# A change to a kernel

A Trainium2 kernel in Tile for eight cores. Each change is traced through the code before it is run; then its result is given, and at the end why.

## The inputs

From the reference program:

~~~python
kernel_name = 'mk_adaln_d1_jaxref_r8_be7687'
~~~

The reference program's inputs, by name, type and shape, before any split over the cores:

~~~text
L0_attn_out: bfloat16 [16, 512, 128]
L0_attn_W_write: bfloat16 [128, 128]
L0_attn_W_read: bfloat16 [128, 128]
L0_attn_decay: bfloat16 [2]
L0_attn_log_alpha: bfloat16 [2]
L0_ffn_router_w: bfloat16 [8, 128]
L0_ffn_w1: bfloat16 [8, 256, 128]
L0_ffn_b1: bfloat16 [8, 256]
L0_ffn_w2: bfloat16 [8, 128, 256]
L0_ffn_b2: bfloat16 [8, 128]
L0_c: bfloat16 [16, 128]
L0_wmod: bfloat16 [128, 768]
~~~

## The kernel

This version passes the check below.

~~~python
import concourse.bass as bass
from concourse import mybir
from concourse.libnrt import PhysicalAddress, logical_to_physical_core_id
from concourse.replica_groups import get_dma_mask_from_physical
ALL = ("core_a", "core_b", "hbm")
BF = mybir.dt.bfloat16
F32 = mybir.dt.float32
ACT = mybir.ActivationFunctionType
ALU = mybir.AluOpType
POOL = mybir.EngineType.Pool
SP = mybir.EngineType.SP
def input_shard_spec():
    return {
        "L0_attn_out": (ALL, None, None),
        "L0_c": (ALL, None),
    }
def _chip(arm):
    base = arm.logical - arm.logical % 8
    phys = [logical_to_physical_core_id(base + r, arm.node_id_4) for r in range(8)]
    return arm.logical % 8, phys
def kernel(tc, ins, outs):
    nc = tc.nc
    out = outs[0]
    x_d = ins["L0_attn_out"]
    groups = [list(range(8))]
    V, A, G_, T = nc.vector, nc.scalar, nc.gpsimd, nc.tensor
    with (
        tc.sbuf_pool(name="const", bufs=1) as cp,
        tc.sbuf_pool(name="work", bufs=2) as wp,
        tc.sbuf_pool(name="hmp", bufs=8) as hp,
        tc.sbuf_pool(name="hsp", bufs=4) as hsp,
        tc.psum_pool(name="acc", bufs=1) as accp,
        tc.psum_pool(name="big", bufs=2) as pp,
        tc.psum_pool(name="mmp", bufs=4) as mp,
        tc.tile_pool(name="dr", bufs=1, space=bass.MemoryType.DRAM) as dp,
    ):
        recv = [dp.tile([7, n, 128], BF, name=f"recv{i}") for i, n in enumerate((512, 256, 256))]
        osb = cp.tile([128, 8, 128], BF, name="osb")
        def ps(name, dt=F32, n=512):
            return pp.tile([128, n], dt, name=name, tag="big")
        def pm(name, dt=F32, n=512):
            return mp.tile([128, n], dt, name=name, tag="mm")
        x = [cp.tile([128, 4, 128], BF, name=f"x{b}") for b in range(2)]
        cst = cp.tile([2, 128], BF, name="cst")
        rwst = cp.tile([8, 128], BF, name="rwst")
        b2st = cp.tile([128, 128], BF, name="b2st")
        b1st = cp.tile([8, 256], BF, name="b1st")
        dec = cp.tile([128, 2], BF, name="dec")
        lal = cp.tile([128, 2], BF, name="lal")
        wmod = cp.tile([128, 768], BF, name="wmod")
        wwr = cp.tile([128, 128], BF, name="wwr")
        wrd = cp.tile([128, 128], BF, name="wrd")
        w1n = cp.tile([128, 8, 2, 128], BF, name="w1n")
        w2n = cp.tile([128, 8, 256], BF, name="w2n")
        w1v = ins["L0_ffn_w1"][:, :, :].rearrange("e (p c) d -> p e c d", c=2)
        w2v = ins["L0_ffn_w2"][:, :, :].rearrange("e h f -> h e f")
        sched = tc.manual_schedule()
        sched.__enter__()
        A.dma_start(out=dec[:], in_=ins["L0_attn_decay"][:].partition_broadcast(128))
        A.dma_start(out=wrd[:], in_=ins["L0_attn_W_read"][:, :])
        A.preload_act_table_set("natural_log_exp_and_others")
        for j in (0, 2):
            nc.sync.dma_start(out=x[0][:, j : j + 2, :], in_=x_d[0, 128 * j : 128 * j + 256, :].rearrange("(j p) d -> p j d", p=128))
        nc.sync.dma_start(out=wmod[:], in_=ins["L0_wmod"][:, :])
        nc.sync.dma_start(out=wwr[:], in_=ins["L0_attn_W_write"][:, :])
        nc.sync.dma_start(out=x[1][:], in_=x_d[1, :, :].rearrange("(j p) d -> p j d", p=128))
        for q in range(2):
            nc.sync.dma_start(out=w1n[:, 4 * q : 4 * q + 4, :, :], in_=w1v[:, 4 * q : 4 * q + 4, :, :])
        for q in range(2):
            nc.sync.dma_start(out=w2n[:, 4 * q : 4 * q + 4, :], in_=w2v[:, 4 * q : 4 * q + 4, :])
        zt = cp.tile([128, 512], BF, name="zt")
        V.memset(zt[:], 0.0)
        ident = cp.tile([128, 128], BF, name="ident")
        V.memset(ident[:], 1.0)
        epsc = cp.tile([128, 1], F32, name="epsc")
        V.memset(epsc[:], 1e-5)
        mhalf = cp.tile([128, 4], F32, name="mhalf")
        V.memset(mhalf[:], -0.5)
        hT = cp.tile([128, 2, 514], BF, name="hT")
        V.memset(hT[:, :, 0:2], 0.0)
        wrT = cp.tile([128, 2, 128], BF, name="wrT")
        V.memset(wrT[:], 0.0)
        V.memset(b2st[:], 0.0)
        upad = [cp.tile([128, 4, 128], BF, name=f"u{b}") for b in range(2)]
        for b in range(2):
            V.memset(upad[b][:], 0.0)
        ones = cp.tile([128, 128], BF, name="ones")
        V.memset(ones[:], 1.0)
        G_.dma_start(out=cst[:], in_=ins["L0_c"][:, :])
        G_.dma_start(out=lal[:], in_=ins["L0_attn_log_alpha"][:].partition_broadcast(128))
        G_.affine_select(out=ident[:], in_=ident[:], compare_op=ALU.is_equal, fill=0.0, base=0,
                         pattern=[[-1, 128]], channel_multiplier=1)
        diff = cp.tile([128, 128], F32, name="diff")
        G_.iota(diff[:], pattern=[[1, 128]], base=-1, channel_multiplier=-1, allow_small_or_imprecise_dtypes=True)
        kcol = cp.tile([128, 1], F32, name="kcol")
        G_.iota(kcol[:], pattern=[[0, 1]], base=127, channel_multiplier=-1, allow_small_or_imprecise_dtypes=True)
        ramp = cp.tile([128, 384], F32, name="ramp")
        G_.iota(ramp[:], pattern=[[1, 384]], base=0, channel_multiplier=0, allow_small_or_imprecise_dtypes=True)
        with tc.collective(replica_groups=groups, shared_outs=[t[:] for t in recv], sems=3) as cc:
            def warm(k, n=512):
                t = pm("warm")
                for _ in range(k):
                    T.matmul(t[:, 0:n], lhsT=zt[:, 0:128], rhs=zt[:, 0:n], start=True, stop=True)
            nmr = [cp.tile([128, 4], F32, name=f"nmr{b}") for b in range(2)]
            def norm_a(b, src, js):
                for j in js:
                    A.activation(xn[0][b][:, j, :], src[:, j, :], ACT.Identity, scale=rs[0][b][:, j : j + 1], bias=nmr[b][:, j : j + 1])
            def nmr_v(b):
                V.scalar_tensor_tensor(out=nmr[b][:], in0=mv[0][b][:, :, 0], scalar=-1.0, in1=rs[0][b][:], op0=ALU.mult, op1=ALU.mult)
            warm(5)
            st = [[cp.tile([128, 4, 6], F32, name=f"st{k}{b}") for b in range(2)] for k in range(2)]
            mv = [[cp.tile([128, 4, 2], F32, name=f"mv{k}{b}") for b in range(2)] for k in range(2)]
            rs = [[cp.tile([128, 4], F32, name=f"rs{k}{b}") for b in range(2)] for k in range(2)]
            xn = [[cp.tile([128, 4, 128], BF, name=f"xn{k}{b}") for b in range(2)] for k in range(2)]
            def bn(k, b, src, js=range(4)):
                for j in js:
                    V.bn_stats(out=st[k][b][:, j, :], in_=src[:, j, :])
            def aggr(k, b):
                for j in range(4):
                    V.bn_aggr(out=mv[k][b][:, j, :], in_=st[k][b][:, j, :])
            def rstd_ln(k, b):
                A.activation(rs[k][b][:], mv[k][b][:, :, 1], ACT.Ln, bias=epsc[:])
            def rstd_exp(k, b):
                A.activation(rs[k][b][:], rs[k][b][:], ACT.Exp, scale=-0.5)
            def rstd_pool(k, b):
                V.tensor_scalar(out=rs[k][b][:], in0=mv[k][b][:, :, 1], scalar1=1e-5, scalar2=None, op0=ALU.add)
                G_.tensor_tensor(out=rs[k][b][:], in0=rs[k][b][:], in1=mhalf[:], op=ALU.pow)
            def norm(k, b, src, js=range(4), eng=V):
                for j in js:
                    eng.tensor_scalar(out=xn[k][b][:, j, :], in0=src[:, j, :], scalar1=mv[k][b][:, j, 0:1],
                                      scalar2=rs[k][b][:, j : j + 1], op0=ALU.subtract, op1=ALU.mult)
            def trans(k, b):
                tp = ps("tp", BF)
                for j in range(4):
                    T.transpose(tp[:, 128 * j : 128 * j + 128], xn[k][b][:, j, :], ident[:])
                return tp
            edec = cp.tile([128, 2], F32, name="edec")
            nlg = cp.tile([128, 2], F32, name="nlg")
            lg = cp.tile([128, 2], F32, name="lg")
            lgc = cp.tile([128, 1], F32, name="lgc")
            cT = cp.tile([128, 2], F32, name="cT")
            sg = cp.tile([128, 2], F32, name="sg")
            sf = cp.tile([128, 2], F32, name="sf")
            sc = cp.tile([128, 2, 2], BF, name="sc")
            mod = cp.tile([128, 6, 2], F32, name="mod")
            opc = cp.tile([128, 6, 2], F32, name="opc")
            sgn = cp.tile([128, 6, 2], F32, name="sgn")
            clp = cp.tile([128, 6, 2], F32, name="clp")
            gat = cp.tile([128, 6, 2], F32, name="gat")
            al = cp.tile([128, 2], F32, name="al")
            M = cp.tile([128, 2, 128], F32, name="M")
            gp = cp.tile([128, 2], F32, name="gp")
            G = cp.tile([128, 3, 128], BF, name="G")
            dga = cp.tile([128, 2, 128], BF, name="dga")
            dgb = cp.tile([128, 2, 128], BF, name="dgb")
            A0 = cp.tile([128, 2, 128], BF, name="A0")
            Wc = cp.tile([128, 2, 2, 128], BF, name="Wc")
            rwT = cp.tile([128, 8], BF, name="rwT")
            b1T = cp.tile([128, 2, 8], F32, name="b1T")
            gbrow = cp.tile([128, 2, 128], F32, name="gbrow")
            W1T = cp.tile([128, 16, 128], BF, name="W1T")
            W2T = cp.tile([128, 16, 128], BF, name="W2T")
            W2G = [cp.tile([128, 16, 128], BF, name=f"W2G{b}") for b in range(2)]
            b2g = [cp.tile([128, 128], BF, name=f"b2g{b}") for b in range(2)]
            CB = cp.tile([128, 8, 1024], BF, name="CB")
            h2T = cp.tile([128, 1024], BF, name="h2T")
            x1 = [accp.tile([128, 4, 128], F32, name=f"x1_{b}") for b in range(2)]
            def evac(eng, o, i):
                if eng is A:
                    A.copy(o, i)
                else:
                    V.tensor_copy(out=o, in_=i)
            def ln1_out(b, tp):
                if b:
                    V.tensor_scalar(out=hT[:, b, 2:514], in0=tp[:], scalar1=opc[:, 1, b : b + 1], scalar2=mod[:, 0, b : b + 1],
                                    op0=ALU.mult, op1=ALU.add)
                    return
                A.activation(hT[:, b, 2:514], tp[:], ACT.Identity, scale=opc[:, 1, b : b + 1], bias=mod[:, 0, b : b + 1])
            def w_src(which, i):
                return w1n[:, i // 2, i % 2, :] if which == 1 else w2n[:, i // 2, i % 2 :: 2]
            def w_T(which, q, t):
                for i in range(8):
                    T.transpose(t[:, 128 * i : 128 * i + 128], w_src(which, 8 * q + i), ident[:])
            def w_ev(which, q, t, eng, half=None):
                dst = (W1T if which == 1 else W2T)[:, 8 * q : 8 * q + 8, :].rearrange("p a b -> p (a b)")
                sl = slice(0, 1024) if half is None else slice(512 * half, 512 * half + 512)
                evac(eng, dst[:, sl], t[:, sl])
            def build_small(alloc, eng):
                sp = alloc("st2", BF, 32)
                T.transpose(sp[:, 0:8], rwst[:], ident[0:8, 0:8])
                for c in range(2):
                    T.transpose(sp[:, 8 + 8 * c : 16 + 8 * c], b1st[:, c::2], ident[0:8, 0:8])
                evac(eng, rwT[:], sp[:, 0:8])
                evac(eng, b1T[:], sp[:, 8:24].rearrange("p (c k) -> p c k", c=2))
            def build_dgb():
                for b in range(2):
                    V.tensor_scalar(out=dgb[:, b, :], in0=ident[:], scalar1=gat[:, 5, b : b + 1], scalar2=None, op0=ALU.mult)
            def gbrow_m(t):
                T.matmul(t[:, 0:256], lhsT=ones[:], rhs=dgb[:].rearrange("p a b -> p (a b)"), start=True, stop=True)
                A.copy(gbrow[:].rearrange("p a b -> p (a b)"), t[:, 0:256])
            def fold_b2(b):
                G_.tensor_tensor(out=b2g[b][:], in0=b2st[:], in1=gbrow[:, b, :], op=ALU.mult)
            def fold_w2(b, q):
                G_.tensor_tensor(out=W2G[b][:, 8 * q : 8 * q + 8, :], in0=W2T[:, 8 * q : 8 * q + 8, :],
                                 in1=gbrow[:, b : b + 1, :].to_broadcast([128, 8, 128]), op=ALU.mult)
            def H(b, n, sh=0):
                return hT[:, b, 2 - sh + 128 * n : 130 - sh + 128 * n]
            hTg, wkg, vv, SM, Pm = {}, {}, {}, {}, {}
            def a_hTg(b, es=range(3)):
                for e in es:
                    t = wp.tile([128, 3 - e, 128], BF, name=f"hTg{e}")
                    G_.tensor_tensor(out=t[:], in0=hT[:, b, 2 + 128 * (e + 1) : 514].rearrange("p (n c) -> p n c", c=128),
                                     in1=G[:, e : e + 1, :].to_broadcast([128, 3 - e, 128]), op=ALU.mult)
                    hTg[b, e] = t
            wkt, ppt = {}, {}
            def a_wc(b, eng):
                evac(eng, Wc[:, b, :, :].rearrange("p h o -> p (h o)"), wct[b])
            wct = {}
            def a_wkm(b):
                wkt[b] = ps("wkp", F32, 384)
                for n in range(3):
                    T.matmul(wkt[b][:, 128 * n : 128 * n + 128], lhsT=H(b, n, 1), rhs=ident[:], start=(n == 0), stop=(n == 2))
            def a_wke(b):
                wkg[b] = wp.tile([128, 3, 2, 64], BF, name="wkg")
                V.tensor_tensor(out=wkg[b][:], in0=wkt[b][:].rearrange("p (n h d) -> p n h d", n=3, h=2),
                                in1=gp[:].unsqueeze(1).unsqueeze(3).to_broadcast([128, 3, 2, 64]), op=ALU.mult)
            vpt = {}
            def a_vm(b, q):
                if q == 0:
                    vv[b] = wp.tile([128, 4, 2, 128], BF, name="vv")
                vpt[b, q] = pm("vps")
                for n in range(2):
                    T.matmul(vpt[b, q][:, 256 * n : 256 * n + 256], lhsT=H(b, 2 * q + n),
                             rhs=Wc[:, b, :, :].rearrange("p h o -> p (h o)"), start=(n == 0), stop=(n == 1))
            def a_ve(b, eng, q):
                evac(eng, vv[b][:, 2 * q : 2 * q + 2, :, :].rearrange("p a h o -> p (a h o)"), vpt[b, q][:])
            spt = {}
            def a_sm(b):
                SM[b] = wp.tile([128, 2, 4, 128], BF, name="SM")
                spt[b] = [pm("sps")[:] for h in range(2)]
                for h in range(2):
                    a_sm1(b, h)
            def a_sm1(b, h):
                if b:
                    if h == 0:
                        SM[b] = wp.tile([128, 2, 4, 128], BF, name="SM")
                        spt[b] = {}
                    spt[b][h] = ps("sps")[:]
                sl = slice(64 * h, 64 * h + 64)
                for n in range(4):
                    T.matmul(spt[b][h][:, 128 * n : 128 * n + 128], lhsT=H(b, n, 1)[sl], rhs=H(b, n)[sl],
                             start=(n == 0), stop=(n == 3))
            def a_se(b):
                for h in range(2):
                    a_se1(b, h)
            def a_se1(b, h):
                    V.tensor_tensor(out=SM[b][:, h, :, :], in0=spt[b][h].rearrange("p (n c) -> p n c", n=4),
                                    in1=M[:, h : h + 1, :].to_broadcast([128, 4, 128]), op=ALU.mult)
            def a_pm(b):
                Pp = ppt[b] = (pm if b else ps)("Pp", F32, 384)
                for n in range(3):
                    for h in range(2):
                        sl = slice(64 * h, 64 * h + 64)
                        T.matmul(Pp[sl, 128 * n : 128 * n + 128], lhsT=wkg[b][:, n, h, :], rhs=vv[b][:, n, h, :],
                                 start=(n == 0), stop=(n == 2))
            def a_pe(b, eng):
                Pm[b] = wp.tile([128, 3, 128], BF, name="Pm")
                evac(eng, Pm[b][:].rearrange("p a b -> p (a b)"), ppt[b][:])
            def a_x1a(b):
                X = x1[b]
                T.matmul(X[:].rearrange("p a b -> p (a b)"), lhsT=ident[:], rhs=x[b][:].rearrange("p a b -> p (a b)"),
                         start=True, stop=False)
                for n in range(4):
                    T.matmul(X[:, n, :], lhsT=H(b, n), rhs=dga[:, b, :], start=False, stop=False)
            def a_x1b(b):
                for h in range(2):
                    for n in range(4):
                        T.matmul(x1[b][:, n, :], lhsT=SM[b][:, h, n, :], rhs=vv[b][:, n, h, :], start=False, stop=False)
            def a_x1c(b):
                for n in range(1, 4):
                    for m in range(n):
                        T.matmul(x1[b][:, n, :], lhsT=hTg[b, n - 1 - m][:, m, :], rhs=Pm[b][:, m, :], start=False,
                                 stop=(n == 3 and m == 2))
            def ln2_out(b, eng, tp):
                o = h2T[:, 512 * b : 512 * b + 512]
                if eng is A:
                    A.activation(o, tp[:], ACT.Identity, scale=opc[:, 4, b : b + 1], bias=mod[:, 3, b : b + 1])
                else:
                    V.tensor_scalar(out=o, in0=tp[:], scalar1=opc[:, 4, b : b + 1], scalar2=mod[:, 3, b : b + 1],
                                    op0=ALU.mult, op1=ALU.add)
            rt = {}
            lpt, upt = {}, {}
            def r_lm(b):
                lp = lpt[b] = ps("lp", F32, 32)[:] if b else wt[:, 480:512]
                for n in range(4):
                    o = 512 * b + 128 * n
                    T.matmul(lp[:, 8 * n : 8 * n + 8], lhsT=h2T[:, o : o + 128], rhs=rwT[:], start=(n == 0), stop=(n == 3))
            def r_top(b):
                lg8 = lpt[b].rearrange("p (n e) -> p n e", n=4)
                mx = wp.tile([128, 4, 8], F32, name="mx")
                for n in range(4):
                    V.max(out=mx[:, n, :], in_=lg8[:, n, :])
                ms = wp.tile([128, 4, 1], F32, name="ms")
                V.tensor_tensor(out=ms[:], in0=mx[:, :, 0:1], in1=mx[:, :, 1:2], op=ALU.add)
                mk = wp.tile([128, 4, 8], F32, name="mk")
                V.tensor_tensor(out=mk[:], in0=lg8, in1=mx[:, :, 1:2].to_broadcast([128, 4, 8]), op=ALU.is_ge)
                z = wp.tile([128, 4, 8], F32, name="z")
                V.scalar_tensor_tensor(out=z[:], in0=ms[:].to_broadcast([128, 4, 8]), scalar=-0.5, in1=lg8,
                                       op0=ALU.mult, op1=ALU.add)
                th = wp.tile([128, 4, 8], F32, name="th")
                rt[b] = th, mk, z, upad[b][:, :, 0:8]
            def r_tanh(b):
                th, mk, z, u = rt[b]
                A.activation(th[:], z[:], ACT.Tanh)
            uT = [cp.tile([128, 512], BF, name=f"uT{b}") for b in range(2)]
            def r_u(b):
                th, mk, z, u = rt[b]
                V.scalar_tensor_tensor(out=u, in0=th[:], scalar=1.0, in1=mk[:], op0=ALU.add, op1=ALU.mult)
            def r_up(b):
                u = rt[b][3]
                up = upt[b] = ps("up")
                for n in range(4):
                    T.matmul(up[:, 128 * n : 128 * n + 128], lhsT=upad[b][:, n, :], rhs=ident[:], start=(n == 0), stop=(n == 3))
            def r_ut(b):
                V.tensor_copy(out=uT[b][:], in_=upt[b][:])
                for e in range(8):
                    nc.sync.dma_start(out=CB[:, e, 512 * b : 512 * b + 512], in_=uT[b][e : e + 1, :].unsqueeze(1).to_broadcast([1, 128, 512]))
            def y_b2(b):
                for n in range(4):
                    T.matmul(x1[b][:, n, :], lhsT=uT[b][:, 128 * n : 128 * n + 128], rhs=b2g[b][:],
                             start=False, stop=False,
                             skip_group_check=True)
            units = [(e, 0, 512) for e in range(8)] + [(e, 512, 512) for e in range(6)]
            units += [(e, t0, 256) for t0 in (512, 768) for e in (6, 7)]
            steps = []
            for k, (e, t0, tn) in enumerate(units):
                steps += [(k, c, 0, tn) for c in range(2)]
            mt, hmt, hst = {}, {}, {}
            def mm1(s):
                k, c, o0, n = steps[s]
                e, t0, tn = units[k]
                mt[s] = pm("mm")
                if 8 <= s < 14:
                    T.matmul(mt[s][:, 0:256], lhsT=zt[:, 0:128], rhs=zt[:, 0:256], start=True, stop=True)
                for o in range(0, n, 512):
                    w = min(512, n - o)
                    T.matmul(mt[s][:, o : o + w], lhsT=W1T[:, 2 * e + c, :], rhs=h2T[:, t0 + o0 + o : t0 + o0 + o + w],
                             start=True, stop=True)
            def gelu(s):
                k, c, o0, n = steps[s]
                e, t0, tn = units[k]
                if k not in hmt:
                    hmt[k] = hp.tile([128, 2, 512], BF, name="hmid")
                A.activation(hmt[k][:, c, o0 : o0 + n], mt.pop(s)[:, 0:n], ACT.Gelu, bias=b1T[:, c, e : e + 1])
            def gate(k, eng=V, cs=(0, 2), ts=None):
                e, t0, tn = units[k]
                if k not in hst:
                    hst[k] = hsp.tile([128, 2, 512], BF, name="hs")
                a, z = cs
                i, j = ts or (0, tn)
                eng.tensor_tensor(out=hst[k][:, a:z, i:j], in0=hmt[k][:, a:z, i:j],
                                  in1=CB[:, e : e + 1, t0 + i : t0 + j].to_broadcast([128, z - a, j - i]), op=ALU.mult)
            def mm2(k, cs=(0, 1), blks=None):
                e, t0, tn = units[k]
                for c in cs:
                    for blk in blks or range(t0 // 128, (t0 + tn) // 128):
                        o = 128 * blk - t0
                        T.matmul(x1[blk // 4][:, blk % 4, :], lhsT=hst[k][:, c, o : o + 128], rhs=W2G[t0 // 512][:, 2 * e + c, :],
                                 start=False, stop=False, skip_group_check=True)
            def send(piece, t0, tn):
                b, o0 = divmod(t0, 512)
                tok = "(j p) d -> p j d"
                src = osb[:, t0 // 128 : (t0 + tn) // 128, :]
                for arm in tc.SwitchCoreId([POOL, SP], n=512):
                    r, phys = _chip(arm)
                    if r == 0:
                        for k in range(t0 // 256, (t0 + tn) // 256):
                            own(k, G_)
                        cc.wait_entry_barrier(synchronizes=[recv[piece][:]])
                        total = sum(get_dma_mask_from_physical(phys[k], phys[0]).bit_count() for k in range(1, 8))
                        cc.wait_inc(cc.sems[piece], total, acquire=[recv[piece][:]])
                        nc.sync.dma_start(out=out[2 + b :: 2, o0 : o0 + tn, :], in_=recv[piece][:])
                    else:
                        dst = PhysicalAddress.from_phys(phys[0])
                        cc.remote_dma(recv[piece][r - 1, :, :].rearrange(tok, p=128), src, remote_sem=cc.sems[piece],
                                      pid=dst.pnc, routing_id=dst.rid,
                                      dma_engine_mask=get_dma_mask_from_physical(phys[r], phys[0]))
            wx = x1[1][:].rearrange("p a b -> p (a b)").bitcast(BF)
            A.activation(edec[:], dec[:], ACT.Exp, scale=-1.0)
            stp = ps("stp", BF, 128)
            T.transpose(stp[:, 0:2], cst[:], ident[0:2, 0:2])
            bn(0, 0, x[0], (0, 1))
            V.tensor_copy(out=cT[:], in_=stp[:, 0:2])
            A.activation(sg[:], cT[:], ACT.Exp, scale=-1.0)
            A.activation(nlg[:], edec[:], ACT.Ln, bias=1.0)
            A.activation(sg[:], sg[:], ACT.Ln, bias=1.0)
            bn(0, 0, x[0], (2, 3))
            G_.tensor_scalar(out=lg[:], in0=nlg[:], scalar1=-1.0, scalar2=None, op0=ALU.mult)
            for h in range(2):
                sl = slice(64 * h, 64 * h + 64)
                G_.tensor_scalar(out=lgc[sl, :], in0=nlg[sl, h : h + 1], scalar1=-1.0, scalar2=None, op0=ALU.mult)
            A.activation(al[:], lal[:], ACT.Exp)
            A.activation(sg[:], sg[:], ACT.Exp, scale=-1.0)
            G_.dma_start(out=rwst[:], in_=ins["L0_ffn_router_w"][:, :])
            G_.dma_start(out=b1st[:], in_=ins["L0_ffn_b1"][:, :])
            G_.dma_start(out=b2st[0:8, :], in_=ins["L0_ffn_b2"][:, :])
            aggr(0, 0)
            A.activation(gp[:, 0:1], kcol[:], ACT.Exp, scale=lg[:, 0:1])
            rstd_ln(0, 0)
            A.activation(gp[:, 1:2], kcol[:], ACT.Exp, scale=lg[:, 1:2])
            rstd_exp(0, 0)
            warm(1)
            wrp = ps("wrp", BF, 128)
            T.transpose(wrp[:], wrd[:], ident[:])
            V.tensor_tensor(out=sc[:, 0, :], in0=cT[:], in1=sg[:], op=ALU.mult)
            V.tensor_tensor(out=sf[:], in0=cT[:], in1=sg[:], op=ALU.mult)
            V.tensor_scalar(out=wrT[0:64, 0, :], in0=wrp[0:64, :], scalar1=al[0:64, 0:1], scalar2=None, op0=ALU.mult)
            V.tensor_tensor(out=sc[:, 1, :], in0=sf[:], in1=sc[:, 0, :], op=ALU.subtract)
            V.tensor_scalar(out=wrT[64:128, 1, :], in0=wrp[64:128, :], scalar1=al[64:128, 1:2], scalar2=None, op0=ALU.mult)
            nmr_v(0)
            warm(4, 256)
            mps = ps("mps", F32, 24)
            for i in range(6):
                T.matmul(mps[:, 4 * i : 4 * i + 4], lhsT=wmod[:, 128 * i : 128 * i + 128],
                         rhs=sc[:].rearrange("p a b -> p (a b)"), start=(i == 0), stop=(i == 5))
            a0p = ps("a0p", F32, 256)
            for h in range(2):
                T.matmul(a0p[:, 128 * h : 128 * h + 128], lhsT=wrT[:, h, :], rhs=wwr[:], start=(h == 0), stop=(h == 1))
            warm(2, 256)
            norm_a(0, x[0], (3,))
            norm(0, 0, x[0], (0,))
            V.tensor_reduce(out=mod[:], in_=mps[:].rearrange("p (i s b) -> p i b s", i=6, s=2),
                            axis=mybir.AxisListType.X, op=ALU.add)
            norm(0, 0, x[0], (1, 2))
            V.scalar_tensor_tensor(out=clp[:], in0=mod[:], scalar=-1.0, in1=mod[:], op0=ALU.mult, op1=ALU.max)
            V.tensor_scalar(out=sgn[:], in0=mod[:], scalar1=0.0, scalar2=0.5, op0=ALU.is_ge, op1=ALU.subtract)
            V.tensor_scalar(out=opc[:], in0=mod[:], scalar1=1.0, scalar2=None, op0=ALU.add)
            V.scalar_tensor_tensor(out=gat[:], in0=clp[:], scalar=0.25, in1=sgn[:], op0=ALU.max, op1=ALU.mult)
            A.activation(G[:].rearrange("p a b -> p (a b)"), ramp[:], ACT.Exp, scale=lgc[:])
            A.copy(A0[:].rearrange("p h d -> p (h d)"), a0p[:])
            tp0 = trans(0, 0)
            for b in range(2):
                V.tensor_scalar(out=dga[:, b, :], in0=ident[:], scalar1=gat[:, 2, b : b + 1], scalar2=2.0,
                                op0=ALU.mult, op1=ALU.mult)
            def decay_mask(h):
                A.activation(M[:, h, :], diff[:], ACT.Exp, scale=lg[:, h : h + 1])
                G_.affine_select(out=M[:, h, :], in_=M[:, h, :], compare_op=ALU.is_gt, fill=0.0, base=0,
                                 pattern=[[1, 128]], channel_multiplier=-1)
            ln1_out(0, tp0)
            w_T(1, 0, wx)
            for b in range(2):
                wct[b] = pm("wcp")[:, 0:256] if b == 0 else ps("wcp", F32, 256)[:]
                for h in range(2):
                    T.matmul(wct[b][:, 128 * h : 128 * h + 128], lhsT=A0[:, h, :], rhs=dga[:, b, :],
                             start=(h == 0), stop=(h == 1))
            a_hTg(0, (2,))
            decay_mask(0)
            decay_mask(1)
            a_hTg(0, (0, 1))
            a_wc(0, V)
            build_dgb()
            bn(0, 1, x[1], (0,))
            a_wkm(0)
            a_vm(0, 0)
            a_sm(0)
            a_vm(0, 1)
            a_x1a(0)
            a_wke(0)
            a_se(0)
            a_ve(0, A, 0)
            a_ve(0, A, 1)
            a_wc(1, A)
            a_pm(0)
            a_x1b(0)
            a_pe(0, A)
            w_ev(1, 0, wx, A, 0)
            bn(0, 1, x[1], (1, 2, 3))
            aggr(0, 1)
            rstd_ln(0, 1)
            rstd_exp(0, 1)
            w_ev(1, 0, wx, A, 1)
            a_x1c(0)
            bn(1, 0, x1[0], (0, 1))
            nmr_v(1)
            bn(1, 0, x1[0], (2, 3))
            w1q = pm("w1q", BF, 1024)
            w_T(1, 1, w1q)
            w_T(2, 0, wx)
            aggr(1, 0)
            norm_a(1, x[1], (0,))
            rstd_ln(1, 0)
            rstd_exp(1, 0)
            norm_a(1, x[1], (1,))
            A.preload_act_table_set("gelu_and_others")
            w_ev(2, 0, wx, A)
            norm(0, 1, x[1], (3, 2))
            build_small(ps, V)
            wt = pm("warm")
            def dummy(k, n=512):
                for _ in range(k):
                    T.matmul(wt[:, 0:n], lhsT=zt[:, 0:128], rhs=zt[:, 0:n], start=True, stop=True)
            dummy(2)
            tp1 = trans(0, 1)
            norm(1, 0, x1[0])
            w_ev(1, 1, w1q, V, 0)
            tp2 = ps("tp", BF)
            for j in range(4):
                T.transpose(tp2[:, 128 * j : 128 * j + 128], xn[1][0][:, j, :], ident[:])
                if j < 3:
                    dummy(1, 256)
            gbrow_m(wt)
            ln2_out(0, V, tp2)
            ln1_out(1, tp1)
            w_ev(1, 1, w1q, V, 1)
            a_hTg(1)
            mm1(0)
            r_lm(0)
            mm1(1)
            r_top(0)
            a_wkm(1)
            a_sm1(1, 0)
            a_vm(1, 0)
            a_vm(1, 1)
            mm1(2)
            a_x1a(1)
            def w2q_T():
                ev["w2q"] = ps("w2q", BF, 1024)
                w_T(2, 1, ev["w2q"])
            def own(k, eng=A):
                eng.dma_start(out=out[k // 2, 256 * (k % 2) : 256 * (k % 2) + 256, :].rearrange("(j p) d -> p j d", p=128),
                            in_=osb[:, 2 * k : 2 * k + 2, :])
            def d(f, *a):
                return lambda: f(*a)
            def fin_copy(eng, n0, b=1):
                evac(eng, osb[:, 4 * b + n0 : 4 * b + n0 + 2, :].rearrange("p a b -> p (a b)"),
                     x1[b][:, n0 : n0 + 2, :].rearrange("p a b -> p (a b)"))
            pre = {
                1: [d(r_tanh, 0), d(a_wke, 1), d(r_u, 0), d(r_up, 0)],
                13: [d(r_tanh, 1), d(r_u, 1), d(r_up, 1), d(r_ut, 1)],
            }
            ev = {
                0: [d(fold_b2, 0), d(fold_w2, 0, 0)],
                1: [d(a_ve, 1, A, 0), d(a_ve, 1, A, 1), d(a_se1, 1, 0), d(r_ut, 0), d(a_sm1, 1, 1), d(a_se1, 1, 1),
                    d(a_pm, 1), d(a_pe, 1, V), d(a_x1b, 1), d(fold_w2, 1, 0)],
                2: [d(a_x1c, 1), d(bn, 1, 1, x1[1]), d(aggr, 1, 1), d(rstd_pool, 1, 1)],
                3: [d(w2q_T)],
                4: [lambda: w_ev(2, 1, ev["w2q"], V), d(fold_w2, 0, 1), d(fold_b2, 1), d(fold_w2, 1, 1)],
                5: [d(y_b2, 0), d(gate, 0), d(mm2, 0)],
                6: [d(norm, 1, 1, x1[1])],
                7: [lambda: ev.update(tp=trans(1, 1)), d(gate, 1), lambda: ln2_out(1, V, ev["tp"])],
                8: [d(mm2, 1), d(r_lm, 1), d(gate, 2)],
                9: [d(r_top, 1), d(gate, 3), d(mm2, 2)],
                10: [d(mm2, 3)],
                11: [d(gate, 4)],
                12: [d(gate, 5, G_), d(mm2, 4)],
                13: [d(gate, 6)],
                15: [d(mm2, 6), d(gate, 7)],
                16: [d(mm2, 5)],
                17: [d(mm2, 7), d(fin_copy, V, 0, 0), d(fin_copy, V, 2, 0), lambda: send(0, 0, 512), d(gate, 8)],
                18: [d(y_b2, 1), d(mm2, 8)],
                19: [d(gate, 9)],
                20: [d(mm2, 9)],
                21: [d(gate, 10)],
                23: [d(mm2, 10), d(gate, 11)],
                25: [d(mm2, 11), d(gate, 12)],
                27: [d(mm2, 12), d(gate, 13)],
                29: [d(mm2, 13), d(gate, 14)],
                31: [d(mm2, 14), d(gate, 15)],
                33: [d(mm2, 15), d(gate, 16), d(fin_copy, V, 0), lambda: send(1, 512, 256)],
                34: [d(mm2, 16), d(gate, 17, V, (0, 1))],
            }
            LA = 3
            for s in range(len(steps)):
                gelu(s)
                for f in pre.get(s, ()):
                    f()
                if s + LA < len(steps):
                    mm1(s + LA)
                for f in ev.get(s, ()):
                    f()
            gate(17, V, (1, 2))
            mm2(17)
            fin_copy(A, 2)
            send(2, 768, 256)
            sched.__exit__(None, None, None)
~~~

## The check

Each version is built for the chip and then run in the instruction-level simulator with its race detector on. The run must end, and the outputs must be finite and agree with the reference within bounds. A version can fail by a data race, a semaphore race, a deadlock, NaN or inf, wrong values, a read of memory that it has not written, or a refusal by the build. The simulator fills memory that was never written with NaN and refuses most reads of bytes that still belong to an earlier tile. Tile gives a tile its slot at its first write; tiles of one tag take their slots in the order in which the code first writes them, while other ready work may be reordered; a deadlock over slots is found when the kernel is built.

## Change 1, to the kernel above

~~~diff
--- before.py
+++ after.py
@@ -200,9 +200,9 @@
                 A.copy(gbrow[:].rearrange("p a b -> p (a b)"), t[:, 0:256])
             def fold_b2(b):
                 G_.tensor_tensor(out=b2g[b][:], in0=b2st[:], in1=gbrow[:, b, :], op=ALU.mult)
-            def fold_w2(b, q):
-                G_.tensor_tensor(out=W2G[b][:, 8 * q : 8 * q + 8, :], in0=W2T[:, 8 * q : 8 * q + 8, :],
-                                 in1=gbrow[:, b : b + 1, :].to_broadcast([128, 8, 128]), op=ALU.mult)
+            def fold_w2(b, i, j):
+                G_.tensor_tensor(out=W2G[b][:, i:j, :], in0=W2T[:, i:j, :],
+                                 in1=gbrow[:, b : b + 1, :].to_broadcast([128, j - i, 128]), op=ALU.mult)
             def H(b, n, sh=0):
                 return hT[:, b, 2 - sh + 128 * n : 130 - sh + 128 * n]
             hTg, wkg, vv, SM, Pm = {}, {}, {}, {}, {}
@@ -272,8 +272,8 @@
                          start=True, stop=False)
                 for n in range(4):
                     T.matmul(X[:, n, :], lhsT=H(b, n), rhs=dga[:, b, :], start=False, stop=False)
-            def a_x1b(b):
-                for h in range(2):
+            def a_x1b(b, hs=range(2)):
+                for h in hs:
                     for n in range(4):
                         T.matmul(x1[b][:, n, :], lhsT=SM[b][:, h, n, :], rhs=vv[b][:, n, h, :], start=False, stop=False)
             def a_x1c(b):
@@ -340,7 +340,7 @@
                 k, c, o0, n = steps[s]
                 e, t0, tn = units[k]
                 mt[s] = pm("mm")
-                if 8 <= s < 14:
+                if 8 <= s < 11:
                     T.matmul(mt[s][:, 0:256], lhsT=zt[:, 0:128], rhs=zt[:, 0:256], start=True, stop=True)
                 for o in range(0, n, 512):
                     w = min(512, n - o)
@@ -522,7 +522,6 @@
             a_vm(1, 0)
             a_vm(1, 1)
             mm1(2)
-            a_x1a(1)
             def w2q_T():
                 ev["w2q"] = ps("w2q", BF, 1024)
                 w_T(2, 1, ev["w2q"])
@@ -535,28 +534,29 @@
                 evac(eng, osb[:, 4 * b + n0 : 4 * b + n0 + 2, :].rearrange("p a b -> p (a b)"),
                      x1[b][:, n0 : n0 + 2, :].rearrange("p a b -> p (a b)"))
             pre = {
-                1: [d(r_tanh, 0), d(a_wke, 1), d(r_u, 0), d(r_up, 0)],
-                13: [d(r_tanh, 1), d(r_u, 1), d(r_up, 1), d(r_ut, 1)],
+                1: [d(r_tanh, 0), d(a_wke, 1), d(r_u, 0), d(r_up, 0), d(a_se1, 1, 0), d(r_ut, 0), d(a_sm1, 1, 1), d(a_se1, 1, 1),
+                    d(a_x1a, 1)],
+                12: [d(r_tanh, 1), d(r_u, 1), d(r_up, 1), d(r_ut, 1)],
             }
             ev = {
-                0: [d(fold_b2, 0), d(fold_w2, 0, 0)],
-                1: [d(a_ve, 1, A, 0), d(a_ve, 1, A, 1), d(a_se1, 1, 0), d(r_ut, 0), d(a_sm1, 1, 1), d(a_se1, 1, 1),
-                    d(a_pm, 1), d(a_pe, 1, V), d(a_x1b, 1), d(fold_w2, 1, 0)],
-                2: [d(a_x1c, 1), d(bn, 1, 1, x1[1]), d(aggr, 1, 1), d(rstd_pool, 1, 1)],
+                0: [d(fold_b2, 0), d(fold_w2, 0, 0, 8)],
+                1: [d(a_ve, 1, A, 0), d(a_ve, 1, A, 1), d(a_pm, 1), d(a_pe, 1, V), d(a_x1b, 1, (0,)), d(fold_w2, 1, 0, 4)],
+                2: [d(a_x1b, 1, (1,)), d(a_x1c, 1), d(bn, 1, 1, x1[1]), d(aggr, 1, 1), d(rstd_pool, 1, 1)],
                 3: [d(w2q_T)],
-                4: [lambda: w_ev(2, 1, ev["w2q"], V), d(fold_w2, 0, 1), d(fold_b2, 1), d(fold_w2, 1, 1)],
-                5: [d(y_b2, 0), d(gate, 0), d(mm2, 0)],
+                4: [d(gate, 0), lambda: w_ev(2, 1, ev["w2q"], V), d(fold_w2, 0, 8, 16), d(fold_w2, 1, 4, 8), d(fold_b2, 1),
+                    d(fold_w2, 1, 8, 16), d(y_b2, 0)],
+                5: [d(mm2, 0)],
                 6: [d(norm, 1, 1, x1[1])],
                 7: [lambda: ev.update(tp=trans(1, 1)), d(gate, 1), lambda: ln2_out(1, V, ev["tp"])],
                 8: [d(mm2, 1), d(r_lm, 1), d(gate, 2)],
                 9: [d(r_top, 1), d(gate, 3), d(mm2, 2)],
                 10: [d(mm2, 3)],
                 11: [d(gate, 4)],
-                12: [d(gate, 5, G_), d(mm2, 4)],
+                12: [d(gate, 5), d(mm2, 4)],
                 13: [d(gate, 6)],
+                14: [d(mm2, 5)],
                 15: [d(mm2, 6), d(gate, 7)],
-                16: [d(mm2, 5)],
-                17: [d(mm2, 7), d(fin_copy, V, 0, 0), d(fin_copy, V, 2, 0), lambda: send(0, 0, 512), d(gate, 8)],
+                17: [d(gate, 8), d(mm2, 7), d(fin_copy, V, 0, 0), d(fin_copy, V, 2, 0), lambda: send(0, 0, 512)],
                 18: [d(y_b2, 1), d(mm2, 8)],
                 19: [d(gate, 9)],
                 20: [d(mm2, 9)],
~~~

### Trace

1. Hunks in order.
- `fold_w2(b, i, j)`: the Pool product W2T × gbrow → W2G[b] takes a block range i:j instead of a half q.
- `a_x1b(b, hs=range(2))`: accumulation into the x1[b] bank can be split by head.
- `mm1`: the zero matmul into an "mm" tile runs for s = 8..10 instead of 8..13.
- `a_x1a(1)` leaves the pre-loop code; it writes the x1_1 bank.
- `pre[1]` gains a_se1(1,0), r_ut(0), a_sm1(1,1), a_se1(1,1), a_x1a(1); tag "big", SM[1], uT[0], CB. `pre[13]` becomes `pre[12]`.
- `ev` 0, 1, 2, 4, 5: fold_w2 ranges, split a_x1b, gate(0) and y_b2(0) one step earlier.
- `ev` 12, 14, 16, 17: gate(5) to V, mm2(5) from 16 to 14, gate(8) ahead of mm2(7).

2. fold_w2 coverage. b=0 gets 0:8 (ev 0) and 8:16 (ev 4). b=1 gets 0:4 (ev 1), 4:8 and 8:16 (ev 4). All 16 blocks are written in both. Sources: W2T 0:8 comes from `w_ev(2, 0, wx, A)` before the loop; 8:16 from `w_ev(2, 1, ev["w2q"], V)`, which precedes fold_w2(0,8,16) inside ev[4]. The broadcast `[128, j - i, 128]` matches in0 for widths 8 and 4. No two-argument-plus-self call in the old form remains. All operands are SBUF, so Pool can access them.

3. Does moving a_x1a(1) let an x1[1] accumulation start without it? First trip to touch it: pre[1] ends with a_x1a(1), whose first matmul has `start=True` over all 512 columns of the bank. a_x1b(1,(0,)) is in ev[1], a_x1b(1,(1,)) and a_x1c(1) in ev[2]; all on TensorE and later. The Trainium skill's PSUM page says matmuls complete in program order, so the clear comes first. The bank's earlier content is `wx`; its last reader `w_ev(2, 0, wx, A)` is traced before the loop, and the same tile x1[1] carries the dependency. The inputs dga, x[1] and hT[:,1] are written before the loop. Closed.

4. Tag "big", 2 slots, in first-write order near the loop: wkp(1), sps(1,0), up(0), sps(1,1), w2q, tp(1,1), lp(1), up(1).
- up(0) takes wkp's slot: a_wke(1) precedes r_up(0) in pre[1].
- sps(1,1) takes sps(1,0)'s slot: a_se1(1,0) now precedes it in pre[1].
- w2q (s=3) takes up(0)'s: the r_ut(0) copy is in pre[1].
- tp (s=7) takes sps(1,1)'s: a_se1(1,1) is in pre[1].
- lp(1) (s=8) takes w2q's: w_ev at s=4.
- up(1) (s=12) takes tp's: ln2_out(1) at s=7.
Each release is written before the next allocation. No cycle there.

5. Tag "mm", 4 slots. Before the loop: w1q, wt, mm0, mm1, vps(1,0), vps(1,1), mm2. mm2 needs mm0's slot, released by gelu(0), which is later in the text but on ScalarE, waiting only for mm1(0). At s=0 mm1(3) waits for gelu(1), likewise. At s=1 mm1(4) needs vps(1,0), released by a_ve(1,A,0) in ev[1]. Can the newly inserted pre[1] work close a cycle with that? ScalarE order is gelu(0), gelu(1), tanh, a_ve, a_ve. The VectorE work a_wke, r_u, a_se1(1,0), uT copy, a_se1(1,1) depends on tanh and on TensorE instructions that all precede mm1(4). Within pre[1], TensorE r_up(0), a_sm1(1,1), a_x1a(1) depend on a_wke(1), r_u and a_se1(1,0) only. Nothing there waits on mm1(4). Then Pp takes vps(1,1)'s slot after a_ve(1,A,1); between them mm5 to mm8 take mm2's (gelu 2), mm3's, mm4's and Pp's (a_pe in ev[1]). From there mm1(s+3) waits for gelu(s−1). Closed.

6. Split a_x1b. TensorE order is a_pm(1), a_x1b h=0, mm1(5), a_x1b h=1, a_x1c. SM[1] h=1 is written by a_se1(1,1) in pre[1]; vv[1] by both a_ve. mm1(5) between is in another bank, so its `start=True` cannot clear x1_1's bits: the PSUM page confines a clear to the output's bank. bn(1,1,x1[1]) follows a_x1c in ev[2], so all 4 blocks are complete.

7. Step s=4. gate(0) on V reads hmt[0] (gelu 0 and 1) and CB[:,0,0:512], loaded by r_ut(0)'s sync DMA; Tile makes V wait on it, and that DMA depends only on the uT copy. w_ev(2,1) behind it on V is delayed, not blocked. y_b2(0) needs uT[0] and b2g[0] (fold_b2 in ev[0]). x1[0] is last read for LN2 by norm(1,0) before the loop. mm2(0) at s=5 follows hst[0] and W2G[0] 0:2.

8. pre[12]. r_top(1) at s=9 wrote th's inputs z and mk; tanh, r_u, r_up, r_ut follow in that order. upad[1] columns 8: were zeroed. TensorE before r_up(1): mm2(3) needs gate(3) at s=9, mm1(14) needs gelu(10). No back edge. After r_ut(1), uT[1] and CB's second half have first readers y_b2(1) at 18 and gate(8) at 17.

9. hs (4 slots) and hmid (8). hst[4] at 11 needs mm2(0) at 5; hst[5] at 12 needs mm2(1) at 8; hst[6] at 13 needs mm2(2); hst[7] at 15 needs mm2(3) at 10; hst[8] at 17 needs mm2(4) at 12, so placing gate(8) before mm2(7) is safe; hst[9] needs mm2(5), now at 14; hst[11] at 23 needs mm2(7) at 17. Last: hst[17] at 34 needs mm2(13) at 29. hmt[8] at s=16 needs gate(0) at 4; hmt[13] at 26 needs gate(5) at 12.

gate(5) on V has the same SBUF operands, all starting at partition 0, and reads gelu(10) and gelu(11). mm2(5) at 14 follows it. fin_copy of x1[0] at 17 follows mm2(0..7): steps 5, 8, 9, 10, 12, 14, 15, 17. All eight units are present once.

10. Fewer zero matmuls: could s = 11..13 miss an initialisation? The real matmul in mm1 has `start=True` over the full n=512 columns gelu reads, so the zero product never mattered.

11. Weighing. The riskiest move is a_sm1(1,1) ahead of mm1(4), where slots are tight; it closes because a_se1(1,0) stands before a_sm1(1,1) in pre[1] and ScalarE's a_ve needs nothing behind mm1(4). No race, unwritten read or lost term appears. The remaining risk is an unseen builder rule. A pass is forecast.

Verdict before the run: it passes the check (chance of passing: 90 in 100).

### Result

The version passed the check.

## Why change 1 passed

A near version read memory that it had not written, or went out of bounds:

~~~text
concourse.bass_interp.WorkerFailure: Worker process crashed during simulation: 1 (exit code 1), 2 (exit code 1), 3 (exit code 1), 4 (exit code 1), 5 (exit code 1), 6 (exit code 1), 7 (exit code 1), 8 (exit code 1)
Worker 1 raised RuntimeError: Attempt to read data for sbuf tensor hmid_780 (id: 124) accessed memory that's potentially conflicting with
- hmid_520 (line 353, id: 101)
(The other workers' errors are in this exception's `raised`, and on stderr.)
~~~

From that version to this one:

~~~diff
--- before.py
+++ after.py
@@ -557,6 +557,5 @@
                 14: [d(mm2, 5)],
                 15: [d(mm2, 6), d(gate, 7)],
-                16: [d(gate, 8)],
-                17: [d(mm2, 7), d(fin_copy, V, 0, 0), d(fin_copy, V, 2, 0), lambda: send(0, 0, 512)],
+                17: [d(gate, 8), d(mm2, 7), d(fin_copy, V, 0, 0), d(fin_copy, V, 2, 0), lambda: send(0, 0, 512)],
                 18: [d(y_b2, 1), d(mm2, 8)],
                 19: [d(gate, 9)],
~~~

The easiest break is a `gate` issued before the halves of its `hmid` tile that it reads exist. The deciding rules are Tile's and the stated check's: Tile orders a read only after writes that the program has already issued, and the simulator refuses most reads of bytes that still belong to an earlier tile.

Unit 8 is steps 16 and 17. `gelu(16)` writes `hmt[8][:, 0]` and `gelu(17)` writes `hmt[8][:, 1]`. `gate(8)` uses the default `cs=(0, 2)` and reads both. In this version `d(gate, 8)` stands first in `ev[17]`, and the loop calls `gelu(s)` before `ev`, so both halves are written.

The near version had `16: [d(gate, 8)]`, which is issued before `gelu(17)`. The `c=1` half of the new tile then had no writer. `hmp` has `bufs=8`, so the ninth tile takes a slot that an earlier one held, here likely the first one's. `hmid_780` is therefore `hmt[8]`, the only `hmid` tile whose read the two versions place differently, and `hmid_520` is likely `hmt[0]`; the message names the two tiles but not their units. That none of Tile's own waits could have repaired the order follows from the issue order, since Tile makes the later `gelu(17)` follow the read.

Placing `gate(8)` ahead of `mm2(7)` in `ev[17]` is safe: its `hs` slot is freed by `mm2(4)` in `ev[12]`. A chip run of the near version was not run.

The trace in hindsight. The forecast was right. Steps 4, 5 and 9 carried it with the slot counts for `big`, `mm`, `hs` and `hmid`, which recount correctly. For `gate(8)`, step 9 checked only the free slots, "hst[8] at 17 needs mm2(4) at 12"; it never set `gelu(17)` ahead of the read, as it did with "reads gelu(10) and gelu(11)" for `gate(5)`. That is the risk which the near version met.

Step 8 is false in "th's inputs z and mk": `r_tanh` reads `z` alone, and `mk` is read by `r_u`. Step 11's doubt about an unseen builder rule is settled by the pass.

To carry over. When a consumer moves to an earlier step of a software-pipelined loop, list every slice that it reads and check that the call writing each slice is issued before it; a free pool slot does not show that the tile has been filled.
